# A change to a kernel

A Trainium2 kernel in raw Bass. Each change is traced through the code before it is run; then its result is given, and at the end why.

## The inputs

The reference program's inputs, by name, type and shape:

~~~text
x: float32 [8, 512, 256]
cond_8: float32 [8, 8]
L0_cond_skill_gate: float32 [8, 256, 1024]
L0_cond_skill_up: float32 [8, 256, 1024]
L0_cond_skill_down: float32 [8, 1024, 256]
L0_cond_shared_gate: float32 [256, 1024]
L0_cond_shared_up: float32 [256, 1024]
L0_cond_shared_down: float32 [1024, 256]
L1_cond_W_base: float32 [256, 256]
L1_cond_b_base: float32 [256]
L1_cond_As: float32 [8, 16, 256]
L1_cond_Bs: float32 [8, 256, 16]
~~~

## The kernel

This version passes the check below. Parts that the changes do not touch are left out, as marked.

~~~python
from contextlib import ExitStack
import concourse.bass as bass
from concourse import mybir
ALU = mybir.AluOpType
ACT = mybir.ActivationFunctionType
AX_X = mybir.AxisListType.X
F32 = mybir.dt.float32
F32R = mybir.dt.float32r
U32 = mybir.dt.uint32
P = 128
TOP_K = 2
MOE_SCALE = 1.0 / 12
LORA_SCALE = 32.0 / 16
GATE, UP = 0, 1
S2, S3, S4, S1, A11, A22, A12 = range(7)
B11, B21, B22, T1, T2, T3, T4 = range(7)
A21, B12 = S1, T1
BLOCKS_A = [[A11, A12], [A21, A22]]
BLOCKS_B = [[B11, B12], [B21, B22]]
PRODUCTS = [(0, A11, B11, True), (2, S1, T1, True), (3, S3, T3, True), (1, S2, T2, True),
            (0, A12, B21, False), (2, S4, B22, False), (3, A22, T4, False)]
NP = len(PRODUCTS)
BANKS = [0, 2, 3, 1]
def cond_resid_kernel(nc, x, cond, skill_gate, skill_up, skill_down, shared_gate, shared_up,
                      shared_down, w_base, b_base, lora_a, lora_b, out):
    B, S, H = x.shape
    E, _, I = skill_gate.shape
    R = lora_a.shape[1]
    HC = H // P
    IC = I // P
    PAIRS = IC // 2
    PW = 2 * P
    TT = S // P
    K = TOP_K * IC
    Q = B // 2
    NU = Q * PAIRS
# ... lines 37 to 39 left out
    CONST_STEP = 4
    BW_STEP = 8
    COEF_STEP = 13
    FOLD_STEP = 9
    W_EFF_STEP = 12
    X_STEP = 10
    SEVEN = [3, 5, 7]
    NS = len(SEVEN)
    HS = S // 2
    with ExitStack() as ctx:
        def sb(name, shape, dt=F32):
            return ctx.enter_context(nc.sbuf_tensor(name, shape, dt))
        def psum(name):
            return ctx.enter_context(nc.psum_tensor(name, [P, 512], F32))
        def sem(name):
            return ctx.enter_context(nc.semaphore(name))
# ... lines 56 to 58 left out
        inner_s = [sb(f"inner_{n}", [P, 4, S], F32R) for n in ("hi", "lo")]
        raw01 = sb("raw01", [P, 2, 6 * PW])
        xbuf = sb("xbuf", [P, 12 * PW])
        post = sb("post", [P, 11 * S])
        stage = sb("stage", [P, 2, HC * S])
# ... lines 64 to 90 left out
        xt_dram = nc.dram_tensor("xt_scratch", [B, P, HC * S], F32, kind="Internal").ap()
        sh_dram = nc.dram_tensor("sh_scratch", [B, P, HC * S], F32, kind="Internal").ap()
        LO = 2 * NP * P
        def left(j, hl, part, n):
            at = hl * LO + (part * NP + n) * P
            return wide[:, j, at:at + P]
        def lefts(j, hl, parts, n0, n1):
            v = wide[:, j, hl * LO:(hl + 1) * LO].rearrange("p (g n c) -> p g n c", g=2, n=NP)
            return v[:, parts, n0:n1, :]
        def left_c(hl, part, c):
            at = hl * LO + (part * NP + S1 + 2 * c) * P
            return wide[:, 0, at:at + 2 * P]
        def shared_down_of(hl, j, p, m):
            at = ((hl * PAIRS + j) * 2 + p) * H + m * P
            return sh_dn[:, at:at + P]
        def shared_down_pair(hl, j):
            at = (hl * PAIRS + j) * 2 * H
            return sh_dn[:, at:at + 2 * H]
        def right(q, hl, n):
            at = (hl * NP + n) * S
            return xc[q % 2][:, at:at + S]
        def xt(r, c):
            at = (r * HC + c) * S
            return xbuf[:, at:at + S]
# ... lines 115 to 122 left out
        i_t = [post[:, (7 + n) * S:(8 + n) * S] for n in range(4)]
        raw = [raw01[:, 0, :], raw01[:, 1, :], xbuf[:, 0:6 * PW], xbuf[:, 6 * PW:12 * PW]]
        def raw_gu(slot):
            return raw[slot][:, 0:4 * PW]
        def raw_dn(slot):
            return raw[slot][:, 4 * PW:6 * PW]
        def raw4(j):
            return raw[j % 2][:, 0:4 * PW].rearrange("p (g n c) -> p g n c", g=2, n=4)
        def raw_part(slot, part):
            return raw[slot][:, part * 2 * PW:(part + 1) * 2 * PW].rearrange("p (c i) -> p c i", c=HC)
        EX = 6 * PW
        def ex_all(hl, j):
            return wide[:, j, hl * EX:(hl + 1) * EX]
        def ex_gu_all(hl, j):
            return wide[:, j, hl * EX:hl * EX + 4 * PW]
        def ex_dn_all(hl, j):
            return wide[:, j, hl * EX + 4 * PW:(hl + 1) * EX]
        def ex_gu(hl, j, part, c, p):
            at = hl * EX + (part * HC + c) * PW + p * P
            return wide[:, j, at:at + P]
        def ex_dn(hl, j, p, m):
            at = hl * EX + 4 * PW + p * H + m * P
            return wide[:, j, at:at + P]
        def sums_x(hl):
            return xc[1][:, hl * 1024:(hl + 1) * 1024]
        def sums_w(n_s, hl):
            at = 2048 + n_s % 2 * 2048 + hl * 1024
            return xc[1][:, at:at + 1024].rearrange("p (g n c) -> p g n c", g=2, n=4)
        def ex_left(n_s, hl, part, n):
            if n in (S1, S2, S3, S4):
                return sums_w(n_s, hl)[:, part, n, :]
            c, p = {A11: (0, 1), A12: (1, 1), A22: (1, 0)}[n]
            return ex_gu(hl, SEVEN[n_s] % PAIRS, part, c, p)
        def ex_right(par, hl, n):
            if n in (T1, T2, T3, T4):
                return sums_x(hl)[:, (n - T1) * HS:(n - T1 + 1) * HS]
            at = {B11: 0, B21: S, B22: S + HS}[n]
            return x_cur(par, hl)[:, at:at + HS]
        def x_cur(par, hl):
            return xc[0][:, par * 2048 + hl * 1024:par * 2048 + (hl + 1) * 1024]
        a_s = [xc[0][:, 4096 + n * H:4096 + (n + 1) * H] for n in range(2)]
        bw_s = [xc[0][:, 4608 + n * H:4608 + (n + 1) * H] for n in range(2)]
        w_eff_s = [xc[0][:, 5120 + n * 512:5120 + (n + 1) * 512] for n in range(2)]
        x1_s = [sh_dn[:, n * 1024:(n + 1) * 1024].rearrange("p (c s) -> p c s", c=HC) for n in range(2)]
        gelu = [g_t[0], g_t[1]]
        inner = [i_t[0], i_t[1]]
        base = post[:, 5 * S:7 * S]
        xf = post[:, 9 * S:11 * S]
        x1 = post[:, 0:2 * S]
        xf_first = xbuf[:, 4 * S:6 * S]
        o_row = stage[:, 0, :].rearrange("p (t h) -> p t h", t=TT)
        o_t = post[:, 0:2 * S].rearrange("p (m s) -> p m s", m=HC)
        o_blk = stage[:, 0, :].rearrange("p (m s) -> p m s", m=HC)
        a_nat = post[:, 0:H]
        b_nat = post[:, H:2 * H].rearrange("p (c n) -> p c n", c=HC)
        w_nat = post[:, 2 * H:4 * H].rearrange("p (c h) -> p c h", c=HC)
        t_tmp = stage[:, 0, :]
        ex_u1, ex_c21, ex_v = (post[:, n * S:(n + 1) * S] for n in range(3))
        ex_c2 = post[:, S:3 * S].rearrange("p (t n) -> p t n", t=2)
        ex_c12 = inner[1]
        gate0_landed = sem("gate0_landed")
        up0_landed = sem("up0_landed")
        dn_landed = [sem(f"dn_landed{j}") for j in range(PAIRS)]
        sh_landed = [sem(f"sh_landed{j}") for j in range(PAIRS)]
        raw_landed = [sem(f"raw_landed{j}") for j in range(PAIRS)]
        x_landed = [sem(f"x_landed{r}") for r in range(2)]
        xt_stored = [sem(f"xt_stored{r}") for r in range(2)]
        sh_stored = sem("sh_stored")
        x0_landed = sem("x0_landed")
        xf_landed = sem("xf_landed")
        base_landed = sem("base_landed")
        cond_landed = sem("cond_landed")
        lora_w_landed = sem("lora_w_landed")
        layer1_landed = sem("layer1_landed")
        out_landed = sem("out_landed")
        product_done = sem("product_done")
        turned = sem("turned")
        sh_down_done = sem("sh_down_done")
        gate_done = sem("gate_done")
# ... lines 202 to 223 left out
        w_eff_hi = sem("w_eff_hi")
        left_ready = sem("left_ready")
        sh_dn_ready = sem("sh_dn_ready")
        right_ready = sem("right_ready")
# ... lines 228 to 280 left out
        FIRST = [0, 2, 1, 3]
        FIRST_DONE = [[0, 4, 1, 5], [2, 6, 3, 7]]
        def nth(u, t):
            return 4 * u + (FIRST[t] if u == 0 else t) + 1
        def blocks(u, part, t):
            return (FIRST_DONE[part][t] if u == 0 else 8 * u + 4 * part + t) + 1
        def matrix_no(u, part):
            return 2 * (u - PAIRS) + part
        def products(u, part, n):
            return 8 * PAIRS + NP * matrix_no(u, part) + n + 1
        def rights(q, n):
            return 4 if q == 0 else 4 + NP * (q - 1) + n
        LEFT_BLOCKS = [3, 4, 6, 8]
        LEFT_SUMS = [5, 7, 9, 10]
        LAST_PARTS = [(c, slice(h * S // 2, (h + 1) * S // 2)) for c in range(2) for h in range(2)]
        SPLIT_AT = {0: 2, 2: 3, 5: 4, 6: 5, 9: 6, 10: 7, 13: 8, 14: 9}
        SUMS_AT = {2 * pr - 2: n_s for n_s, pr in enumerate(SEVEN)}
        PER_ROW = K - 2 * NS
        def whole(b, k):
            return b * PER_ROW + k - 2 * sum(2 * pr < k for pr in SEVEN)
        def seventh(b, k):
            return b * NS + sum(2 * pr < k for pr in SEVEN)
        block = ctx.enter_context(nc.Block())
        @block.sync
        def _(sp):
            sg = shared_gate.rearrange("(c p) i -> p c i", p=P)
            su = shared_up.rearrange("(c p) i -> p c i", p=P)
            sd = shared_down.rearrange("(j c p) h -> j p c h", p=P, c=2)
            def load_gate_up(j, gate_landed, up_landed):
                cols = slice(j * PW, (j + 1) * PW)
                sp.dma_start(raw_part(j % 2, GATE), sg[:, :, cols]).then_inc(gate_landed, 16)
                sp.dma_start(raw_part(j % 2, UP), su[:, :, cols]).then_inc(up_landed, 16)
            def load_down(j):
                sp.dma_start(raw_dn(j % 2).rearrange("p (c h) -> p c h", c=2), sd[j]).then_inc(dn_landed[j], 16)
            def load_routed(b, s, pairs):
                e = sp.value_load(top_e[0:1, b, s:s + 1], min_val=0, max_val=E - 1)
                gate = sk_gate[bass.ds(e, 1)].rearrange("e p c i -> (e p) c i")
                up = sk_up[bass.ds(e, 1)].rearrange("e p c i -> (e p) c i")
                down = sk_down[bass.ds(e, 1)].rearrange("e j p c h -> (e j) p c h")
                for j in pairs:
                    if s > 0:
                        sp.wait_ge(weights_ready, b * (TOP_K * PAIRS) + j + 1)
                    else:
                        sp.wait_ge(weights_ready, b * (TOP_K * PAIRS) - PAIRS + j + 1)
                    fill_slot(j, gate, up, down)
            def fill_slot(j, gate, up, down):
                cols = slice(j * PW, (j + 1) * PW)
                sp.dma_start(raw_part(j, GATE), gate[:, :, cols]).then_inc(raw_landed[j], 16)
                sp.dma_start(raw_part(j, UP), up[:, :, cols]).then_inc(raw_landed[j], 16)
                sp.dma_start(raw_dn(j).rearrange("p (c h) -> p c h", c=2), down[j]).then_inc(raw_landed[j], 16)
            def load_x_blocks(b, blk):
                rows = x[b].rearrange("(a r t) h -> r t a h", r=32, t=TT)
                for c in range(HC):
                    for g in range(4):
                        h0 = c * P + 32 * g
                        sp.dma_start(blk[32 * g:32 * (g + 1), c, :].rearrange("r (t a h) -> r t a h", t=TT, h=32),
                                     rows[:, :, :, h0:h0 + 32]).then_inc(x_landed[b % 2], 16)
            def store_xt(qn, r):
                if qn == 0:
                    sp.wait_ge(xt0_in, 2 * r + 2)
                else:
                    sp.wait_ge(xt_in, 4 * (qn - 1) + 2 * r + 2)
                sp.dma_start(xt_dram[2 * qn + r], xbuf[:, r * 2 * S:(r + 1) * 2 * S]).then_inc(xt_stored[r], 16)
            def store_shared(q):
                sp.wait_ge(acc0_out, 2 * (q + 1))
                sp.dma_start(sh_dram[2 * q], stage[:, 0, :]).then_inc(sh_stored, 16)
                sp.wait_ge(acc1_out, 2 * (q + 1))
                sp.dma_start(sh_dram[2 * q + 1], stage[:, 1, :]).then_inc(sh_stored, 16)
            sp.dma_start(x_nat, x_rows[0]).then_inc(x_landed[0], 16)
            load_gate_up(0, gate0_landed, up0_landed)
            sp.dma_start(x_nat1, x_rows[1]).then_inc(x_landed[1], 16)
            load_gate_up(1, sh_landed[1], sh_landed[1])
            load_down(0)
            sp.wait_ge(turned, 2)
            load_x_blocks(2, x_blk)
            load_down(1)
            sp.dma_start(logits[:], cond.partition_broadcast(P)).then_inc(cond_landed, 16)
            store_xt(0, 0)
            store_xt(0, 1)
            sp.wait_ge(left_ready, LEFT_BLOCKS[0])
            sp.wait_ge(s_made, 1)
            sp.wait_ge(sh_dn_ready, 1)
            load_gate_up(2, sh_landed[2], sh_landed[2])
            load_down(2)
            sp.wait_ge(turned, 4)
            load_x_blocks(3, x_blk1)
            sp.dma_start(bias[:], b_base.partition_broadcast(P)).then_inc(layer1_landed, 16)
            with nc.allow_non_contiguous_dma(reason="256 scalars"):
                sp.dma_start(bias_t[:], b_base.rearrange("(c p) -> p c", p=P)).then_inc(layer1_landed, 16)
            with nc.allow_non_contiguous_dma(reason="64 scalars, each to 16 partitions"):
                for e in range(E):
                    sp.dma_start(lora_w[e * R:(e + 1) * R, :],
                                 cond[:, e].partition_broadcast(R)).then_inc(lora_w_landed, 16)
            sp.wait_ge(left_ready, LEFT_BLOCKS[1])
            sp.wait_ge(s_made, 2)
            sp.wait_ge(sh_dn_ready, 2)
            load_gate_up(3, sh_landed[3], sh_landed[3])
            load_down(3)
            def first_expert():
                e = sp.value_load(top_e[0:1, 0, 0:1], min_val=0, max_val=E - 1)
                return (sk_gate[bass.ds(e, 1)].rearrange("e p c i -> (e p) c i"),
                        sk_up[bass.ds(e, 1)].rearrange("e p c i -> (e p) c i"),
                        sk_down[bass.ds(e, 1)].rearrange("e j p c h -> (e j) p c h"))
            for q in range(Q - 1):
                qn = q + 1
                if q > 0:
                    sp.wait_ge(xt_in, 4 * q + 2)
                    load_x_blocks(2 * qn + 1, x_blk)
                store_xt(qn, 0)
                if q > 0:
                    store_shared(q - 1)
                if qn < Q - 1:
                    sp.wait_ge(xt_in, 4 * q + (2 if q == 0 else 4))
                    load_x_blocks(2 * qn + 2, x_blk)
                store_xt(qn, 1)
                if q == 1:
                    sp.wait_ge(experts_known, 1)
                    sp.wait_ge(left_ready, LEFT_SUMS[PAIRS - 1])
                    sp.wait_ge(sh_dn_ready, PAIRS)
                    gate0, up0, down0 = first_expert()
# ... lines 401 to 415 left out
            def store_blocks(b):
                rows = out[b].rearrange("(a r t) h -> r t a h", r=32, t=TT)
                for m in range(HC):
                    sp.wait_ge(o_ready, b * 2 + m + 1)
                    for g in range(4):
                        h0 = m * P + 32 * g
                        sp.dma_start(rows[:, :, :, h0:h0 + 32],
                                     o_blk[32 * g:32 * (g + 1), m, :].rearrange("r (t a h) -> r t a h", t=TT, h=32))\
                            .then_inc(out_landed, 16)
# ... lines 425 to 468 left out
        def _(pool):
            G = nc.gpsimd
# ... lines 471 to 474 left out
            def left_sums(j):
                v = raw[j % 2][:, 0:4 * PW].rearrange("p (g c i) -> p g c i", g=2, c=HC)
                a11, a12 = v[:, :, 0, P:PW], v[:, :, 1, P:PW]
                a21, a22 = v[:, :, 0, 0:P], v[:, :, 1, 0:P]
                s1, s2, s3, s4 = (s_tmp[:, :, n, :] for n in (S1, S2, S3, S4))
                G.tensor_tensor(s1, a21, a22, ALU.add).then_inc(s1_made, 1)
                G.tensor_tensor(s3, a11, a21, ALU.subtract)
                pool.wait_ge(s1_made, 2 * j + 1)
                G.tensor_tensor(s2, s1, a11, ALU.subtract).then_inc(s1_made, 1)
                pool.wait_ge(s1_made, 2 * j + 2)
                G.tensor_tensor(s4, a12, s2, ALU.subtract).then_inc(s_made, 1)
            pool.wait_ge(up0_landed, 16)
            pool.wait_ge(left_ready, LEFT_BLOCKS[0])
            left_sums(0)
            def c22(u, part):
                m = matrix_no(u, part)
                pool.wait_ge(v_done, m + 1)
                pool.wait_ge(u1_done, m + 1)
                if part == GATE:
                    pool.wait_ge(sh_mul, 4 * u)
                else:
                    pool.wait_ge(sh_inner_hi, 4 * u)
                    pool.wait_ge(sh_inner_ready, 4 * u)
                G.tensor_tensor((g_t if part == GATE else i_t)[3], v57, u1, ALU.add).then_inc(c22_done, 1)
            for u in range(NU):
                q, j = divmod(u, PAIRS)
                qn = q + 1
                if q > 0:
                    c22(u, GATE)
                if qn < Q and j == 1:
                    pool.wait_ge(xt_in, 4 * q + 3)
# ... lines 506 to 513 left out
                if q > 0:
                    c22(u, UP)
                if qn < Q and j == 1:
                    pool.wait_ge(xt_in, 4 * q + 4)
# ... lines 518 to 520 left out
                if u < PAIRS - 1:
                    pool.wait_ge(sh_landed[u + 1], 32)
                    pool.wait_ge(left_hi, LEFT_SUMS[u])
                    pool.wait_ge(left_ready, LEFT_SUMS[u])
                    left_sums(u + 1)
            def sums_of_x(b):
                pool.wait_ge(xf_landed, b * 16 + 16)
                t1, t2, t3, t4 = (t_tmp[:, n * HS:(n + 1) * HS] for n in range(4))
                b11, b12, b21, b22 = (xf[:, n * HS:(n + 1) * HS] for n in range(4))
                G.tensor_tensor(t1, b12, b11, ALU.subtract).then_inc(ex_t1_made, 1)
                G.tensor_tensor(t3, b22, b12, ALU.subtract)
                pool.wait_ge(ex_t1_made, b * 2 + 1)
                G.tensor_tensor(t2, b22, t1, ALU.subtract).then_inc(ex_t1_made, 1)
                pool.wait_ge(ex_t1_made, b * 2 + 2)
                G.tensor_tensor(t4, b21, t2, ALU.subtract).then_inc(ex_t_made, 1)
            def sums_of_weights(b, n_s):
# ... lines 537 to 540 left out
                v = raw_gu(j).rearrange("p (g c i) -> p g c i", g=2, c=HC)
                a11, a12 = v[:, :, 0, P:PW], v[:, :, 1, P:PW]
                a21, a22 = v[:, :, 0, 0:P], v[:, :, 1, 0:P]
                s1, s2, s3, s4 = (s_tmp[:, :, n, :] for n in (S1, S2, S3, S4))
# ... lines 545 to 550 left out
            def ex_c22(b, n_s):
                st = b * NS + n_s
                pool.wait_ge(ex_v_done, st + 1)
                pool.wait_ge(ex_u1_done, st + 1)
                for part in (GATE, UP):
                    half = slice(part * HS, (part + 1) * HS)
                    last = G.tensor_tensor(ex_v[:, half], ex_v[:, half], ex_u1[:, half], ALU.add)
                last.then_inc(ex_c22_done, 1)
# ... lines 559 to 585 left out
        def _(pe):
            PASSES = [(0, 0), (0, 1), (1, 0)]
            def product(dst, left_, right_, start, stop, adds=False):
                for n, (a, b) in enumerate(PASSES):
                    last = pe.matmul(dst, left_[a], right_[b], start=start and n == 0,
                                     stop=stop and n == len(PASSES) - 1, skip_group_check=adds)
                return last
            def output(j, part, t, bank):
                for c in range(HC):
                    last = product(ring[bank][:], [left(j, hl, part, BLOCKS_A[t // 2][c]) for hl in range(2)],
                                   [right(0, hl, BLOCKS_B[c][t % 2]) for hl in range(2)], c == 0, c == HC - 1)
                last.then_inc(product_done, 1)
            def first_unit():
                for c in range(HC):
                    pe.wait_ge(left_hi, c + 1)
                    pe.wait_ge(right_hi, c + 1)
                    for i, bank in ((0, 0), (1, 2)):
                        pe.matmul(ring[bank][:], left(0, 0, GATE, BLOCKS_A[i][c]), right(0, 0, BLOCKS_B[c][0]),
                                  start=c == 0, stop=False)
                    pe.wait_ge(left_ready, c + 1)
                    for i, bank in ((0, 0), (1, 2)):
                        pe.matmul(ring[bank][:], left(0, 1, GATE, BLOCKS_A[i][c]), right(0, 0, BLOCKS_B[c][0]),
                                  start=False, stop=False)
                    pe.wait_ge(right_ready, c + 1)
                    for i, bank in ((0, 0), (1, 2)):
                        last = pe.matmul(ring[bank][:], left(0, 0, GATE, BLOCKS_A[i][c]),
                                         right(0, 1, BLOCKS_B[c][0]), start=False, stop=c == HC - 1)
                        if c == HC - 1:
                            last.then_inc(product_done, 1)
                pe.wait_ge(x_landed[1], 16)
                for c in range(HC):
                    turn(acc[1][c], x_nat1, c)
                pe.wait_ge(left_ready, LEFT_BLOCKS[0])
                output(0, UP, 0, 3)
                output(0, UP, 2, 1)
                pe.wait_ge(right_ready, 4)
                pe.wait_ge(sh_gelu, 1)
                output(0, GATE, 1, 0)
                pe.wait_ge(sh_gelu, 2)
                output(0, GATE, 3, 2)
                pe.wait_ge(sh_mul, 1)
                output(0, UP, 1, 3)
                pe.wait_ge(sh_mul, 2)
                output(0, UP, 3, 1)
            def outputs(u, part):
                for t in range(4):
                    if part == GATE and t == 0:
                        pe.wait_ge(left_ready, LEFT_BLOCKS[u])
                    if part == UP:
                        pe.wait_ge(sh_gelu, 4 * u + t + 1)
                    elif u == 1:
                        pe.wait_ge(sh_gelu if t < 2 else sh_mul, 3 + t % 2)
                    else:
                        pe.wait_ge(sh_mul, 4 * (u - 1) + t + 1)
                    output(u, part, t, BANKS[t])
            def matrix(u, part):
                q, j = divmod(u, PAIRS)
                m = matrix_no(u, part)
                if part == GATE and q == 1:
                    pe.wait_ge(left_ready, LEFT_SUMS[j])
                for n, (bank, a, b, opens) in enumerate(PRODUCTS):
                    if j == 0 and part == GATE:
                        pe.wait_ge(right_ready, rights(q, [1, 3, 4, 6, 6, 6, 7][n]))
                    if n == 0:
                        if part == UP:
                            pe.wait_ge(sh_gelu, 4 * u + 1)
                        else:
# ... lines 653 to 673 left out
                    pe.wait_ge(sh_dn_ready, j + 1)
                if u == 0 and p == 0:
                    pe.wait_ge(xt0_in, 4)
                if q > 0 and j == 0 and p == 0:
                    pe.wait_ge(acc0_out, 2 * q)
                    pe.wait_ge(acc1_out, 2 * q)
                for b in range(2):
                    pe.wait_ge(sh_inner_ready, 4 * u + 2 * p + b + 1)
                    for m in range(HC):
                        last = product(acc[b][m][:], [shared_down_of(hl, j, 1 - p, m) for hl in range(2)],
                                       [v[:, 2 * p + b, :] for v in inner_s],
                                       j == 0 and p == 0, j == PAIRS - 1 and p == 1)
                last.then_inc(sh_down_done, 1)
            def turn(dst, src, c):
                for t in range(TT):
                    last = pe.transpose(dst[:, t * P:(t + 1) * P], src[:, t, c * P:(c + 1) * P], ident[:])
                last.then_inc(turned, 1)
            pe.wait_ge(ident_ready, 1)
            for _ in range(20):
                pe.transpose(ring[3][:, 0:P], ident[:], ident[:])
            pe.wait_ge(x_landed[0], 16)
            for c in range(HC):
                turn(acc[0][c], x_nat, c)
            first_unit()
            for u in range(1, NU):
                if u < PAIRS:
                    outputs(u, GATE)
                    shared_down_part(u - 1, 0)
                    outputs(u, UP)
                    shared_down_part(u - 1, 1)
                else:
                    matrix(u, GATE)
                    shared_down_part(u - 1, 0)
                    matrix(u, UP)
                    shared_down_part(u - 1, 1)
            def project(par, k, dst, part):
                j, p = k % IC // 2, k % 2
                for c in range(HC):
                    last = product(dst[:], [ex_gu(hl, j, part, c, p) for hl in range(2)],
                                   [x_cur(par, hl)[:, c * S:(c + 1) * S] for hl in range(2)],
                                   c == 0, c == HC - 1)
                return last
            def seven_products(b, par, k, n_s):
                st = b * NS + n_s
                for n, (bank, a_, b_, opens) in enumerate(PRODUCTS):
# ... lines 719 to 729 left out
                    else:
                        pe.wait_ge(ex_v_done, st + 1)
                    for part in (GATE, UP):
                        last = product(ring[bank][:, part * HS:(part + 1) * HS],
                                       [ex_left(n_s, hl, part, a_) for hl in range(2)],
                                       [ex_right(par, hl, b_) for hl in range(2)],
                                       opens and part == GATE, True, True)
                    last.then_inc(ex_product, 1)
            def down_chunk(k):
                return 1 - k % 2 if k // 2 in SEVEN else k % 2
            def down(b, k):
                j, p = k % IC // 2, down_chunk(k)
                pe.wait_ge(inner_ready, b * K + k + 1)
                for m in range(HC):
                    last = product(ps_acc[m][:], [ex_dn(hl, j, p, m) for hl in range(2)],
                                   [v[:, k % 4, :] for v in inner_s], k == 0, k == K - 1)
                    if k == K - 1 and m < HC - 1:
                        last.then_inc(sum_done, 1)
                last.then_inc(down_done, 1)
            def fold(b):
                pe.wait_ge(bw_ready, b + 1)
                for c in range(HC):
                    last = product(ps_misc[0][:, c * H:(c + 1) * H],
                                   [v[:, c * P:(c + 1) * P] for v in a_s], [v for v in bw_s], True, True)
                last.then_inc(fold_done, 1)
            def layer1(b):
                pe.wait_ge(x1_ready, b + 1)
                pe.wait_ge(w_eff_ready, b + 1)
                for m in range(HC):
                    for c in range(HC):
                        last = product(ps_misc[m][:], [w[:, c * H + m * P:c * H + (m + 1) * P] for w in w_eff_s],
                                       [v[:, c, :] for v in x1_s], c == 0, c == HC - 1)
                    last.then_inc(l1_done, 1)
            def down_last():
                b = B - 1
                def one(m, k, hl_w, hl_x):
                    return pe.matmul(ps_acc[m][:], ex_dn(hl_w, k % IC // 2, down_chunk(k), m), inner_s[hl_x][:, k % 4, :],
                                     start=False, stop=k == K - 1 and (hl_w, hl_x) == (0, 1))
# ... lines 768 to 780 left out
                def one(t, c, hl_x, hl_w, start, stop):
                    return pe.matmul(last_bank[t][:, 0:H], x1_s[hl_x][:, c, t * P:(t + 1) * P],
                                     w_eff_s[hl_w][:, c * H:(c + 1) * H], start=start, stop=stop)
# ... lines 784 to 801 left out
            def turn_constants():
                pe.wait_ge(layer1_landed, 6 * 16)
                for c in range(HC):
                    for o in range(HC):
                        pe.transpose(ps_misc[0][:, c * H + o * P:c * H + (o + 1) * P],
                                     w_nat[:, o, c * P:(c + 1) * P], ident[:])
                for o in range(HC):
                    last = pe.transpose(ps_misc[1][:, o * P:(o + 1) * P], b_nat[:, o, :], ident[:])
                last.then_inc(turned_w, 1)
            def row(b, par, first):
                pe.wait_ge(x_ready, b + 1)
                for k in range(K):
# ... lines 814 to 832 left out
                    else:
                        pe.wait_ge(u1_done, 2 * (NU - PAIRS))
                    project(par, k, ring[k % 2], GATE).then_inc(gate_done, 1)
                    if behind_seven:
                        pe.wait_ge(ex_c_done, 2 * st - 1 + k % 2)
                    elif k >= 2:
                        pe.wait_ge(mul_done, whole(b, k - 1))
                    else:
                        pe.wait_ge(c_done, 4 * (NU - PAIRS) - 1 + k)
                    project(par, k, ring[2 + k % 2], UP).then_inc(up_done, 1)
                    if k == 1 and first:
                        shared_down_part(NU - 1, 0)
# ... lines 845 to 873 left out
        def _(act):
            def take_hi(dst, src):
                return nc.scalar.copy(dst, src)
            def gelu_of(dst, src):
                return nc.scalar.activation(dst, src, ACT.Gelu_apprx_tanh)
            def split_left(j):
                act.wait_ge(sh_landed[j], 32)
                take_hi(lefts(j, 0, slice(0, 2), S1, A12 + 1), raw4(j)).then_inc(left_hi, 1)
            def split_sums(j):
                act.wait_ge(s_made, j + 1)
                act.wait_ge(product_done, 8 * (j + 1))
                take_hi(lefts(j, 0, slice(0, 2), S2, S1 + 1), s_tmp).then_inc(left_hi, 1)
            def split_shared_down(j):
                act.wait_ge(dn_landed[j], 16)
                take_hi(shared_down_pair(0, j), raw_dn(j % 2)).then_inc(sh_dn_hi, 1)
            def take_xt(idx, bank):
                act.wait_ge(turned, idx + 1)
                act.wait_ge(right_ready, idx + 1)
                nc.scalar.copy(xt(idx // 2, idx % 2), bank[:]).then_inc(xt0_in, 1)
            def split_right(qn, n, src):
                if qn > 0 and n == B11:
                    if qn > 1:
                        act.wait_ge(product_done, products(PAIRS * (qn - 1) - 1, UP, NP - 1)
                                    if qn > 2 else 8 * PAIRS)
                if qn > 0 and n in (B11, B21, B22):
                    act.wait_ge(xt_in, 4 * (qn - 1) + (1 if n == B11 else 2 if n == B21 else 4))
                take_hi(right(qn, 0, n), src).then_inc(right_hi, 1)
            def split_routed_gu(b, s, j, freed, count):
                act.wait_ge(raw_landed[j], b * (48 * TOP_K) + 48 * (s + 1))
                act.wait_ge(freed, count)
                take_hi(ex_gu_all(0, j), raw_gu(j))
            def split_routed_dn(j):
                take_hi(ex_dn_all(0, j), raw_dn(j)).then_inc(weights_hi, 1)
            def split_routed(b, s, j, freed, count):
                act.wait_ge(raw_landed[j], b * (48 * TOP_K) + 48 * (s + 1))
                act.wait_ge(freed, count)
                take_hi(ex_all(0, j), raw[j]).then_inc(weights_hi, 1)
            act.wait_ge(ident_ready, 1)
            gelu_of(table[:], ident[:, 0:1])
            def inner_part(u, t):
                act.wait_ge(sh_mul, nth(u, t))
                if u > 0 and t % 2 == 0:
                    act.wait_ge(sh_down_done, 2 * (u - 1) + t // 2 + 1)
                take_hi(inner_s[0][:, t, :], i_t[t]).then_inc(sh_inner_hi, 1)
            def gelu_block(u, t, bank):
                act.wait_ge(product_done, blocks(u, GATE, t))
                if u > 0:
                    act.wait_ge(sh_mul, nth(u - 1, t))
                gelu_of(g_t[t], ring[bank][:]).then_inc(sh_gelu, 1)
            def copy_out(u, part):
                m = matrix_no(u, part)
                for n, to, bank in ((0, u1, 0), (1, v57, 2)):
                    act.wait_ge(product_done, products(u, part, n))
                    if n == 0 and m > 0:
                        act.wait_ge(c_done, 2 * m)
                        act.wait_ge(c22_done, m)
                    nc.scalar.copy(to, ring[bank][:]).then_inc(copied, 1)
            def gelu_sums(u):
                m = matrix_no(u, GATE)
                act.wait_ge(product_done, products(u, GATE, 4))
                act.wait_ge(sh_mul, 4 * (u - 1) + 1)
                gelu_of(g_t[0], ring[0][:]).then_inc(sh_gelu, 1)
                for t in range(1, 4):
                    if t < 3:
                        act.wait_ge(c_done, 2 * m + t)
                    else:
                        act.wait_ge(c22_done, m + 1)
                    gelu_of(g_t[t], g_t[t]).then_inc(sh_gelu, 1)
            def acc0_to_stage(q):
                act.wait_ge(sh_down_done, 2 * PAIRS * (q + 1))
                if q < Q - 1:
                    act.wait_ge(right_ready, rights(q + 1, NP))
                else:
                    act.wait_ge(sh_stored, 32 * q)
                for m in range(HC):
                    nc.scalar.copy(stage[:, 0, m * S:(m + 1) * S], acc[0][m][:]).then_inc(acc0_out, 1)
            v0 = raw[0][:, 0:4 * PW].rearrange("p (g c i) -> p g c i", g=2, c=HC)
            act.wait_ge(gate0_landed, 16)
            take_hi(left_c(0, 0, 0), v0[:, 0, 0, :]).then_inc(left_hi, 1)
            act.wait_ge(turned, 1)
            split_right(0, B11, acc[0][0][:])
            take_hi(left_c(0, 0, 1), v0[:, 0, 1, :]).then_inc(left_hi, 1)
            act.wait_ge(turned, 2)
            split_right(0, B21, acc[0][1][:])
            act.wait_ge(up0_landed, 16)
            take_hi(lefts(0, 0, slice(1, 2), S1, A12 + 1), raw4(0)[:, 1:2]).then_inc(left_hi, 1)
            take_xt(0, acc[0][0])
            gelu_block(0, 0, 0)
            gelu_block(0, 2, 2)
            act.wait_ge(turned, 3)
            split_right(0, B12, acc[1][0][:])
            act.wait_ge(turned, 4)
            split_right(0, B22, acc[1][1][:])
            split_left(1)
            take_xt(1, acc[0][1])
            gelu_block(0, 1, 0)
            split_shared_down(0)
            gelu_block(0, 3, 2)
            take_xt(2, acc[1][0])
            take_xt(3, acc[1][1])
# ... lines 974 to 976 left out
            for u in range(1, NU):
# ... lines 978 to 988 left out
                else:
                    copy_out(u, GATE)
                    inner_part(u - 1, 2)
                    inner_part(u - 1, 3)
# ... lines 993 to 1009 left out
                if q > 0:
                    copy_out(u, UP)
                inner_part(u, 0)
                if more and j == 2:
# ... lines 1014 to 1026 left out
                if u in (NU - PAIRS, NU - 3):
                    jr = u - (NU - PAIRS)
                    split_routed_gu(0, 0, jr, product_done, products(u, UP, NP - 1))
                if j == 0:
                    acc0_to_stage(q - 1)
            inner_part(NU - 1, 2)
            inner_part(NU - 1, 3)
            def add_bias(b):
                for m in range(HC):
                    act.wait_ge(l1_done, b * 2 + m + 1)
                    nc.scalar.activation(o_t[:, m, :], ps_misc[m][:], ACT.Identity, bias=bias_t[:, m:m + 1])\
                        .then_inc(o_t_done, 1)
            def layer1_hi(b):
                for c in range(HC):
                    act.wait_ge(x1_done, b * 2 + c + 1)
                    take_hi(x1_s[0][:, c, :], x1[:, c * S:(c + 1) * S]).then_inc(x1_hi, 1)
            def split_sums_x(b, first):
                act.wait_ge(ex_t_made, b + 1)
                if first:
                    act.wait_ge(product_done, products(NU - 1, UP, NP - 1))
                else:
                    act.wait_ge(ex_product, b * (NP * NS))
                take_hi(sums_x(0), t_tmp).then_inc(ex_t_hi, 1)
            def split_sums_w(b, n_s):
                st = b * NS + n_s
                act.wait_ge(ex_s_made, st + 1)
                act.wait_ge(ex_product, st * NP)
                take_hi(sums_w(n_s, 0), s_tmp).then_inc(ex_s_hi, 1)
# ... lines 1055 to 1067 left out
            def ex_gelu_of(b, k, n_s):
                st = b * NS + n_s
                act.wait_ge(ex_product, st * NP + 5)
                act.wait_ge(mul_done, whole(b, k))
                gelu_of(gelu[0][:, 0:HS], ring[0][:, 0:HS]).then_inc(ex_gelu, 1)
                act.wait_ge(ex_c_done, 2 * st + 1)
                gelu_of(gelu[0][:, HS:S], ex_c12[:, 0:HS]).then_inc(ex_gelu, 1)
                act.wait_ge(ex_c_done, 2 * st + 2)
                act.wait_ge(ex_c22_done, st + 1)
                gelu_of(gelu[1].rearrange("p (t n) -> p t n", t=2), ex_c2[:, :, 0:HS]).then_inc(ex_gelu, 1)
            def ex_inner_hi(b, k, n_s):
                st = b * NS + n_s
                for i in range(2):
                    act.wait_ge(ex_mul, 3 * st + 2 + i)
                    act.wait_ge(down_done, b * K + k + i - 3)
                    take_hi(inner_s[0][:, k % 4 + i, :], inner[i]).then_inc(inner_hi, 1)
            def row(b, par, first, last):
                def split_pair(k):
                    pr = SPLIT_AT[k]
                    if pr >= 2 * PAIRS:
                        if not last:
                            split_routed(b + 1, 0, pr - 2 * PAIRS, down_done, b * K + 2 * pr - 6)
                    elif pr >= PAIRS:
                        split_routed(b, 1, pr - PAIRS, down_done, b * K + 2 * pr - 6)
                    elif first:
                        split_routed(b, 0, pr, product_done, products(NU - PAIRS + pr, UP, NP - 1))
                    else:
                        split_routed(b, 0, pr, down_done, b * K + 2 * pr - 6)
# ... lines 1096 to 1152 left out
            for n, (c, cols) in enumerate(LAST_PARTS):
                act.wait_ge(x1_done, (B - 1) * 2 + n + 1)
                take_hi(x1_s[0][:, c, cols], x1[:, c * S:(c + 1) * S][:, cols]).then_inc(x1_hi, 1)
        @block.vector
        def _(dve):
            V = nc.vector
            def take_lo(dst, src, hi):
                return V.tensor_tensor(dst, src, hi.bitcast(F32), ALU.subtract)
            def split_left(j):
                dve.wait_ge(left_hi, LEFT_BLOCKS[j])
                take_lo(lefts(j, 1, slice(0, 2), S1, A12 + 1), raw4(j), lefts(j, 0, slice(0, 2), S1, A12 + 1))\
                    .then_inc(left_ready, 1)
            def split_sums(j):
                dve.wait_ge(left_hi, LEFT_SUMS[j])
                take_lo(lefts(j, 1, slice(0, 2), S2, S1 + 1), s_tmp, lefts(j, 0, slice(0, 2), S2, S1 + 1))\
                    .then_inc(left_ready, 1)
            def split_shared_down(j):
                dve.wait_ge(sh_dn_hi, j + 1)
                take_lo(shared_down_pair(1, j), raw_dn(j % 2), shared_down_pair(0, j)).then_inc(sh_dn_ready, 1)
            def split_right(qn, n, src, done):
                dve.wait_ge(right_hi, done)
                take_lo(right(qn, 1, n), src, right(qn, 0, n)).then_inc(right_ready, 1)
            def turn_x(qn, r):
                dve.wait_ge(x_landed[r], 16 + 128 * qn)
                if qn > 1:
                    dve.wait_ge(right_hi, rights(qn - 1, NP))
                    dve.wait_ge(right_ready, rights(qn - 1, NP))
                dve.wait_ge(xt_stored[r], 16 * qn)
                blk = x_blk1 if qn == 1 and r == 1 else x_blk
                for c in range(HC):
                    V.transpose(xt(r, c), blk[:, c, :]).then_inc(xt_in, 1)
            def split_routed(b, s, j):
                dve.wait_ge(weights_hi, b * (TOP_K * PAIRS) + PAIRS * s + j + 1)
                last = take_lo(ex_all(1, j), raw[j], ex_all(0, j))
                if s * PAIRS + j not in SEVEN:
                    last.then_inc(weights_ready, 1)
            def mul_block(u, t, bank):
                dve.wait_ge(sh_gelu, nth(u, t))
                dve.wait_ge(product_done, blocks(u, UP, t))
                if u > 0:
                    dve.wait_ge(sh_inner_hi, 4 * (u - 1) + t + 1)
                V.tensor_tensor(i_t[t], g_t[t], ring[bank][:], ALU.mult).then_inc(sh_mul, 1)
            def sums(u, part):
                m = matrix_no(u, part)
                dve.wait_ge(product_done, products(u, part, 2))
                dve.wait_ge(copied, 2 * m + 2)
                V.tensor_tensor(v57, ring[3][:], v57, ALU.add).then_inc(v_done, 1)
                dve.wait_ge(product_done, products(u, part, 3))
                V.tensor_tensor(u1, ring[1][:], u1, ALU.add).then_inc(u1_done, 1)
            def off_diagonals(u, part):
                m = matrix_no(u, part)
                dve.wait_ge(u1_done, m + 1)
                for n in range(2):
                    to = (g_t if part == GATE else i_t)[1 + n]
                    dve.wait_ge(product_done, products(u, part, 5 + n))
                    if part == UP:
                        dve.wait_ge(sh_inner_hi, 4 * (u - 1) + 2 + n)
                    V.tensor_tensor(to, ring[2 + n][:], u1, ALU.add).then_inc(c_done, 1)
            def shared_mul(u, t):
                dve.wait_ge(sh_gelu, 4 * u + t + 1)
                m = matrix_no(u, UP)
                if t == 0:
                    dve.wait_ge(product_done, products(u, UP, 4))
                    dve.wait_ge(sh_inner_hi, 4 * (u - 1) + 1)
                    V.tensor_tensor(i_t[0], g_t[0], ring[0][:], ALU.mult).then_inc(sh_mul, 1)
# ... lines 1218 to 1223 left out
            def inner_part(u, t):
                dve.wait_ge(sh_inner_hi, 4 * u + t + 1)
                take_lo(inner_s[1][:, t, :], i_t[t], inner_s[0][:, t, :]).then_inc(sh_inner_ready, 1)
            def acc1_to_stage(q):
                dve.wait_ge(sh_down_done, 2 * PAIRS * (q + 1))
                if q == 0:
                    dve.wait_ge(left_hi, LEFT_SUMS[PAIRS - 1])
                else:
                    dve.wait_ge(sh_stored, 32 * q)
                for m in range(HC):
                    V.tensor_copy(stage[:, 1, m * S:(m + 1) * S], acc[1][m][:]).then_inc(acc1_out, 1)
            def route():
                dve.wait_ge(cond_landed, 16)
                for b in range(B):
                    last = V.max(top[:, b], logits[:, b])
                last.then_inc(routed, 1)
                dve.wait_ge(routed, 1)
                V.tensor_tensor(shifted[:], top[:], top[:, :, 0:1].to_broadcast([P, B, 8]), ALU.subtract)\
                    .then_inc(routed, 1)
                for b in range(B):
                    last = V.max_index(top_e[:, b], top[:, b], logits[:, b])
                last.then_inc(experts_known, 1)
# ... lines 1246 to 1269 left out
            dve.wait_ge(left_hi, 1)
            take_lo(left_c(1, 0, 0), v0[:, 0, 0, :], left_c(0, 0, 0)).then_inc(left_ready, 1)
            split_right(0, B11, acc[0][0][:], 1)
            dve.wait_ge(left_hi, 2)
            take_lo(left_c(1, 0, 1), v0[:, 0, 1, :], left_c(0, 0, 1)).then_inc(left_ready, 1)
            split_right(0, B21, acc[0][1][:], 2)
            dve.wait_ge(left_hi, 3)
            take_lo(lefts(0, 1, slice(1, 2), S1, A12 + 1), raw4(0)[:, 1:2], lefts(0, 0, slice(1, 2), S1, A12 + 1))\
                .then_inc(left_ready, 1)
            split_right(0, B12, acc[1][0][:], 3)
            split_right(0, B22, acc[1][1][:], 4)
# ... lines 1281 to 1350 left out
            def layer1_constants():
                dve.wait_ge(a_hi, 1)
                take_lo(a_s[1], a_nat, a_s[0]).then_inc(a_ready, 1)
                dve.wait_ge(turned_w, 1)
                V.tensor_copy(b_t[:], ps_misc[1][:, 0:H]).then_inc(b_t_done, 1)
                V.tensor_copy(w_id[:], ps_misc[0][:]).then_inc(w_turned, 1)
                dve.wait_ge(w_turned, 1)
                for c in range(HC):
                    d = w_id[:, c * H + c * P:c * H + (c + 1) * P]
                    V.tensor_tensor(d, d, ident[:], ALU.add).then_inc(w_id_done, 1)
            def layer1_sum(b):
                dve.wait_ge(base_ready, b + 1)
                for m in range(HC):
                    if m < HC - 1:
                        dve.wait_ge(sum_done, b + 1)
                    else:
                        dve.wait_ge(down_done, b * K + K)
                    V.tensor_tensor(x1[:, m * S:(m + 1) * S], ps_acc[m][:], base[:, m * S:(m + 1) * S],
                                    ALU.add).then_inc(x1_done, 1)
            def layer1_lo(b):
                dve.wait_ge(x1_hi, b * 2 + 2)
                take_lo(x1_s[1], x1.rearrange("p (c s) -> p c s", c=HC), x1_s[0]).then_inc(x1_ready, 1)
            def turn_output(b):
                dve.wait_ge(out_landed, b * 128)
                dve.wait_ge(o_t_done, b * 2 + 2)
                V.transpose(stage[:, 0, :], post[:, 0:2 * S]).then_inc(o_ready, 2)
            def split_sums_x(b):
                dve.wait_ge(ex_t_hi, b + 1)
                take_lo(sums_x(1), t_tmp, sums_x(0)).then_inc(ex_t_ready, 1)
            def split_sums_w(b, n_s):
                dve.wait_ge(ex_s_hi, b * NS + n_s + 1)
                take_lo(sums_w(n_s, 1), s_tmp, sums_w(n_s, 0)).then_inc(weights_ready, 1)
            def ex_inner(par, s, to, g, up):
                V.scalar_tensor_tensor(out=to, in0=g, scalar=coef_now[:, par, s:s + 1], in1=up,
                                       op0=ALU.mult, op1=ALU.mult).then_inc(ex_mul, 1)
# ... lines 1386 to 1413 left out
                def split_pair(k):
                    pr = SPLIT_AT[k]
                    if pr < 2 * PAIRS:
                        split_routed(b, pr // PAIRS, pr % PAIRS)
                    elif not last:
                        split_routed(b + 1, 0, pr - 2 * PAIRS)
# ... lines 1420 to 1476 left out
            def last_lo(n):
                c, cols = LAST_PARTS[n]
                dve.wait_ge(x1_hi, (B - 1) * 2 + n + 1)
                take_lo(x1_s[1][:, c, cols], x1[:, c * S:(c + 1) * S][:, cols], x1_s[0][:, c, cols])\
                    .then_inc(x1_ready, 1)
# ... lines 1482 to 1487 left out
            for c in range(HC):
# ... lines 1489 to 1492 left out
                for half in range(2):
                    cols = LAST_PARTS[2 * c + half][1]
                    V.tensor_tensor(x1[:, c * S:(c + 1) * S][:, cols], ps_acc[c][:, cols],
                                    base[:, c * S:(c + 1) * S][:, cols], ALU.add).then_inc(x1_done, 1)
                if c == 0:
                    last_lo(0)
# ... lines 1499 to 1505 left out
_INS = ["x", "cond_8", "L0_cond_skill_gate", "L0_cond_skill_up", "L0_cond_skill_down", "L0_cond_shared_gate",
        "L0_cond_shared_up", "L0_cond_shared_down", "L1_cond_W_base", "L1_cond_b_base", "L1_cond_As",
        "L1_cond_Bs"]
def kernel(**inputs):
# ... lines 1510 to 1515 left out
    for name in _INS:
        a = _np.ascontiguousarray(inputs[name])
        arrays[f"in_{name}_dram"] = a
        args.append(nc.dram_tensor(f"in_{name}_dram", a.shape, _mybir.dt.from_np(a.dtype), kind="ExternalInput").ap())
    shape = inputs["x"].shape
    args.append(nc.dram_tensor("out_0_dram", shape, _mybir.dt.float32, kind="ExternalOutput").ap())
# ... lines 1522 to 1525 left out
~~~

## The check

Each version is built for the chip and then run in the instruction-level simulator with its race detector on. The run must end, and the outputs must be finite and agree with the reference within bounds. A version can fail by a data race, a semaphore race, a deadlock, NaN or inf, wrong values, a read of memory that it has not written, or a refusal by the build. The simulator fills memory that was never written with NaN and refuses most reads of bytes that still belong to an earlier tile. The race detector takes semaphore waits and drains, with what follows from them, as order. Queue order serves between TensorE's matmuls and transposes, except in the row-tile case below; on another engine it does not order a compute instruction's write after an earlier compute instruction's read, whatever the distance. It also counts as data races, when nothing orders them, two engines on one PSUM bank and 32-partition quadrant, reads included; two matmuls from different row tiles of one tiling mode into one bank and quadrant; and two Pool instructions in which different Q7 cores both read or both write the same 16 partitions, the cores being counted from each operand's start partition. A wait on an engine's compute instruction covers its earlier compute instructions. Most reads of SBUF or PSUM bytes last written under another tensor's name are refused, padding included.

## Change 1, to the kernel above

~~~diff
--- before.py
+++ after.py
@@ -180,7 +180,7 @@
         ex_u1, ex_c21, ex_v = (post[:, n * S:(n + 1) * S] for n in range(3))
         ex_c2 = post[:, S:3 * S].rearrange("p (t n) -> p t n", t=2)
         ex_c12 = inner[1]
-        gate0_landed = sem("gate0_landed")
+        gate0_landed = [sem(f"gate0_landed{c}") for c in range(HC)]
         up0_landed = sem("up0_landed")
         dn_landed = [sem(f"dn_landed{j}") for j in range(PAIRS)]
         sh_landed = [sem(f"sh_landed{j}") for j in range(PAIRS)]
@@ -306,10 +306,10 @@
             sg = shared_gate.rearrange("(c p) i -> p c i", p=P)
             su = shared_up.rearrange("(c p) i -> p c i", p=P)
             sd = shared_down.rearrange("(j c p) h -> j p c h", p=P, c=2)
-            def load_gate_up(j, gate_landed, up_landed):
+            def load_gate_up(j):
                 cols = slice(j * PW, (j + 1) * PW)
-                sp.dma_start(raw_part(j % 2, GATE), sg[:, :, cols]).then_inc(gate_landed, 16)
-                sp.dma_start(raw_part(j % 2, UP), su[:, :, cols]).then_inc(up_landed, 16)
+                sp.dma_start(raw_part(j % 2, GATE), sg[:, :, cols]).then_inc(sh_landed[j], 16)
+                sp.dma_start(raw_part(j % 2, UP), su[:, :, cols]).then_inc(sh_landed[j], 16)
             def load_down(j):
                 sp.dma_start(raw_dn(j % 2).rearrange("p (c h) -> p c h", c=2), sd[j]).then_inc(dn_landed[j], 16)
             def load_routed(b, s, pairs):
@@ -347,9 +347,11 @@
                 sp.wait_ge(acc1_out, 2 * (q + 1))
                 sp.dma_start(sh_dram[2 * q + 1], stage[:, 1, :]).then_inc(sh_stored, 16)
             sp.dma_start(x_nat, x_rows[0]).then_inc(x_landed[0], 16)
-            load_gate_up(0, gate0_landed, up0_landed)
+            for c in range(HC):
+                sp.dma_start(raw_part(0, GATE)[:, c, :], sg[:, c, 0:PW]).then_inc(gate0_landed[c], 16)
+            sp.dma_start(raw_part(0, UP), su[:, :, 0:PW]).then_inc(up0_landed, 16)
             sp.dma_start(x_nat1, x_rows[1]).then_inc(x_landed[1], 16)
-            load_gate_up(1, sh_landed[1], sh_landed[1])
+            load_gate_up(1)
             load_down(0)
             sp.wait_ge(turned, 2)
             load_x_blocks(2, x_blk)
@@ -360,7 +362,7 @@
             sp.wait_ge(left_ready, LEFT_BLOCKS[0])
             sp.wait_ge(s_made, 1)
             sp.wait_ge(sh_dn_ready, 1)
-            load_gate_up(2, sh_landed[2], sh_landed[2])
+            load_gate_up(2)
             load_down(2)
             sp.wait_ge(turned, 4)
             load_x_blocks(3, x_blk1)
@@ -374,7 +376,7 @@
             sp.wait_ge(left_ready, LEFT_BLOCKS[1])
             sp.wait_ge(s_made, 2)
             sp.wait_ge(sh_dn_ready, 2)
-            load_gate_up(3, sh_landed[3], sh_landed[3])
+            load_gate_up(3)
             load_down(3)
             def first_expert():
                 e = sp.value_load(top_e[0:1, 0, 0:1], min_val=0, max_val=E - 1)
@@ -612,11 +614,11 @@
                                          right(0, 1, BLOCKS_B[c][0]), start=False, stop=c == HC - 1)
                         if c == HC - 1:
                             last.then_inc(product_done, 1)
+                pe.wait_ge(left_ready, LEFT_BLOCKS[0])
+                output(0, UP, 0, 3)
                 pe.wait_ge(x_landed[1], 16)
                 for c in range(HC):
                     turn(acc[1][c], x_nat1, c)
-                pe.wait_ge(left_ready, LEFT_BLOCKS[0])
-                output(0, UP, 0, 3)
                 output(0, UP, 2, 1)
                 pe.wait_ge(right_ready, 4)
                 pe.wait_ge(sh_gelu, 1)
@@ -689,7 +691,7 @@
                     last = pe.transpose(dst[:, t * P:(t + 1) * P], src[:, t, c * P:(c + 1) * P], ident[:])
                 last.then_inc(turned, 1)
             pe.wait_ge(ident_ready, 1)
-            for _ in range(20):
+            for _ in range(13):
                 pe.transpose(ring[3][:, 0:P], ident[:], ident[:])
             pe.wait_ge(x_landed[0], 16)
             for c in range(HC):
@@ -948,10 +950,11 @@
                 for m in range(HC):
                     nc.scalar.copy(stage[:, 0, m * S:(m + 1) * S], acc[0][m][:]).then_inc(acc0_out, 1)
             v0 = raw[0][:, 0:4 * PW].rearrange("p (g c i) -> p g c i", g=2, c=HC)
-            act.wait_ge(gate0_landed, 16)
+            act.wait_ge(gate0_landed[0], 16)
             take_hi(left_c(0, 0, 0), v0[:, 0, 0, :]).then_inc(left_hi, 1)
             act.wait_ge(turned, 1)
             split_right(0, B11, acc[0][0][:])
+            act.wait_ge(gate0_landed[1], 16)
             take_hi(left_c(0, 0, 1), v0[:, 0, 1, :]).then_inc(left_hi, 1)
             act.wait_ge(turned, 2)
             split_right(0, B21, acc[0][1][:])
~~~

### Trace

1. Hunks in order.
 - `gate0_landed` becomes a list of HC = 2 semaphores, one more than before.
 - `load_gate_up(j)` loses its semaphore arguments; both DMAs increment `sh_landed[j]`.
 - The first load becomes two gate DMAs (one per c, on `gate0_landed[c]`) and one up DMA on `up0_landed`, into `raw01[:, 0, 0:1024]`.
 - Calls for j = 1, 2, 3 take the new signature.
 - PE: `output(0, UP, 0, 3)` and its wait move above the `x_landed[1]` wait and the two `turn(acc[1][c], ...)`. This touches `ring[3]`, `acc[1]`, `product_done` and `turned`.
 - Warm-up transposes into `ring[3][:, 0:P]` go from 20 to 13.
 - ACT waits `gate0_landed[0]` before the c = 0 copy and `gate0_landed[1]` before the c = 1 copy.

2. Shapes of the new DMAs. HC = 2, so H = 256, and PW = 256. `raw_part(0, GATE)` is `raw[0][:, 0:512]` viewed as (c i) with i = 256. The destination `[:, c, :]` is [128, 256] at columns 256c, and the source `sg[:, c, 0:PW]` is [128, 256]. Old `cols` for j = 0 was `slice(0, PW)`, so the same bytes land. Both partition dims are 128, in dim 0. The up DMA likewise matches the old j = 0 call. The two gate destinations, 0:256 and 256:512, do not overlap. The shapes and coverage agree.

3. Semaphore counts. Each `gate0_landed[c]` gets one increment of 16 from one DMA, and each waiter asks for 16. The Trainium skill says that only the full 16 of a DMA's completion means all data landed, and that sharing one semaphore between DMAs in flight is the danger; here each gate DMA has its own. `up0_landed` gets 16 from one DMA. `sh_landed[1..3]` get 16 + 16, and both `split_left` and Pool wait 32, the full sum. `sh_landed[0]` gets nothing; `split_left(0)` and Pool's `sh_landed[u + 1]` for u = 0 would be the suspects. u + 1 starts at 1, and the printed ACT start calls `split_left(1)`, with block 0 handled by explicit copies. No printed line waits on `sh_landed[0]`.

4. Does any reader of the gate columns now run before its own half landed? ACT's first copy reads `v0[:, 0, 0, :]`, part GATE, c = 0, columns 0:256: exactly the bytes of `gate0_landed[0]`. Its second reads `v0[:, 0, 1, :]`, columns 256:512, after `gate0_landed[1]`. DVE's `take_lo(left_c(1, 0, 0), ...)` waits `left_hi` 1, which follows the first copy; the c = 1 form waits `left_hi` 2, which follows the second. Pool's `left_sums(0)` reads all 1024 columns after `up0_landed` 16 and `left_ready` 3. That third `left_ready` comes after DVE's wait on `left_hi` 3, which ACT issues behind both gate waits. Both halves are covered through that chain.

5. Overwrite of slot 0. `load_gate_up(2)` writes the same raw slot after `left_ready` 3, `s_made` 1 and `sh_dn_ready` 1. The readers are ACT's copies (below `left_hi` 3), DVE's subtracts (`left_ready` 3) and Pool (`s_made` 1, whose increment is on the last of its four instructions). The chain also follows the landing of both gate DMAs, so there is no write against write either.

6. PE move: are the operands of `output(0, UP, 0, 3)` ready? With t = 0 it reads `BLOCKS_A[0] = [A11, A12]` of part UP, hi and lo, and B11 and B21, hi and lo. UP hi is written by `take_hi(lefts(0, 0, slice(1, 2), S1, A12 + 1), ...)`, indices 3 to 6, so A11 = 4 and A12 = 6 are inside. UP lo is written by the matching `take_lo`, the third `left_ready`. The wait `left_ready` LEFT_BLOCKS[0] = 3 moved along with the call. B11 and B21 lo are `right_ready` 1 and 2; `first_unit` waited `right_ready` c + 1 = 2 in its last trip, and their hi parts precede them through `right_hi`. All operands are written.

7. Could the new order deadlock? PE now needs `left_ready` 3 before it gives `turned` 3 and 4. On ACT, the order up to `left_hi` 3 is gate 0, `turned` 1, B11, gate 1, `turned` 2, B21, `up0_landed`, UP copy. None needs `turned` 3. On DVE, the third `left_ready` stands before `split_right(0, B12, ..., 3)`, the first line needing `turned` 3. SP issues the gate, up and `x_nat1` loads before its first wait, `turned` 2. Next on ACT stand `take_xt(0)` (`right_ready` 1) and the two gelus (`product_done` 1 and 2, both given by the c = 1 loop), then `turned` 3. PE then waits `x_landed[1]`, already issued. `store_xt(0, 0)` blocks SP on `xt0_in` 2, but PE needs no later SP load for `turned` 4. There is no cycle.

8. Do counter meanings shift? `product_done`: gate t0, gate t2, up t0, up t2 remain 1, 2, 3, 4, agreeing with `FIRST_DONE`. `turned`: the acc[0] pair gives 1 and 2, the acc[1] pair 3 and 4; the products do not increment it.

9. Did anything use `product_done` 3 as proof that the acc[1] transposes had finished reading `x_nat1`? That implication is lost. The early consumer of count 3 is `mul_block(0, 0)`, which writes `i_t[0]`. On DVE the multiply needs `sh_gelu` and product 3, and its call is not printed; the printed subtracts of B12 and B22 wait `right_hi` 3 and 4, behind ACT's `turned` 4. A multiply placed after them is ordered behind the transposes. It cannot stand before the first `left_c` subtract, because the products need that. `x_blk1` is filled only after `turned` 4. ACT's gelus 1 and 2 precede the transposes in both versions, so they gain no new freedom. The address of `x_nat1` is left out, but no printed write lost its order with it.

10. PSUM. `ring[3]` receives the 13 warm-up transposes and then the six matmuls of UP t0, all on PE. The Trainium skill says MATMULs start and complete in program order, and the operands are full 128-row tiles. Opening with `start` clears the bank's bits, so stale warm-up data is overwritten. ACT and DVE meanwhile read `acc[0]` and `ring[0]`/`ring[2]`; DVE's read of `ring[3]` waits for product 3. The transposes into `acc[1]` still precede B12's read through `turned` 3. No new bank pair arises.

11. Warm-up of 13 instead of 20: the results are not read, and no semaphore counts them. The builder gains one semaphore; a list index replaces every printed use of the old name.

12. Forecast: no fault was found. The riskiest new access is PE's earlier UP product, closed by `pe.wait_ge(left_ready, LEFT_BLOCKS[0])` moving with it and by `right_ready` 2; next is Pool's read of both gate halves, closed by `left_ready` 3. What remains is unseen aliasing of `x_nat1`. The version is expected to pass.

Verdict before the run: it passes the check (chance of passing: 93 in 100).

### Result

The version passed the check.

## Why change 1 passed

A near version failed with a semaphore race:

~~~text
SemaphoreRace: Activation (I-4764) waits for semaphore $100 gate0_landed >= 16, which can be met by SP (I-53) (incremented it to 16) and also by SP (I-54) (incremented it to 32): on hardware the wait may pass after either.
~~~

From that version to this one:

~~~diff
--- before.py
+++ after.py
@@ -181,5 +181,5 @@
         ex_c2 = post[:, S:3 * S].rearrange("p (t n) -> p t n", t=2)
         ex_c12 = inner[1]
-        gate0_landed = sem("gate0_landed")
+        gate0_landed = [sem(f"gate0_landed{c}") for c in range(HC)]
         up0_landed = sem("up0_landed")
         dn_landed = [sem(f"dn_landed{j}") for j in range(PAIRS)]
@@ -349,5 +349,5 @@
             sp.dma_start(x_nat, x_rows[0]).then_inc(x_landed[0], 16)
             for c in range(HC):
-                sp.dma_start(raw_part(0, GATE)[:, c, :], sg[:, c, 0:PW]).then_inc(gate0_landed, 16)
+                sp.dma_start(raw_part(0, GATE)[:, c, :], sg[:, c, 0:PW]).then_inc(gate0_landed[c], 16)
             sp.dma_start(raw_part(0, UP), su[:, :, 0:PW]).then_inc(up0_landed, 16)
             sp.dma_start(x_nat1, x_rows[1]).then_inc(x_landed[1], 16)
@@ -951,9 +951,9 @@
                     nc.scalar.copy(stage[:, 0, m * S:(m + 1) * S], acc[0][m][:]).then_inc(acc0_out, 1)
             v0 = raw[0][:, 0:4 * PW].rearrange("p (g c i) -> p g c i", g=2, c=HC)
-            act.wait_ge(gate0_landed, 16)
+            act.wait_ge(gate0_landed[0], 16)
             take_hi(left_c(0, 0, 0), v0[:, 0, 0, :]).then_inc(left_hi, 1)
             act.wait_ge(turned, 1)
             split_right(0, B11, acc[0][0][:])
-            act.wait_ge(gate0_landed, 32)
+            act.wait_ge(gate0_landed[1], 16)
             take_hi(left_c(0, 0, 1), v0[:, 0, 1, :]).then_inc(left_hi, 1)
             act.wait_ge(turned, 2)
~~~

The change splits the first gate load into two DMAs so that ACT can start on c = 0 before c = 1 lands. The weak place is ACT's first wait, ahead of `take_hi(left_c(0, 0, 0), v0[:, 0, 0, :])`.

In the near version both DMAs incremented one `gate0_landed`, and ACT waited 16 before the first copy and 32 before the second. The message says that the wait for 16 can be met by SP I-53, which took the count to 16, and also by I-54, which took it to 32. A count of 16 therefore does not name the c = 0 bytes.

The DMA skill page gives the same rule: two DMAs in flight need separate semaphores where a wait is for less than their sum, because early engine completions of one can fill another's count. It reports stale data from this in one trn2 test program; this kernel was not run on a chip.

Here `.then_inc(gate0_landed[c], 16)` gives each DMA its own semaphore, and `act.wait_ge(gate0_landed[0], 16)` and `act.wait_ge(gate0_landed[1], 16)` each need one DMA's full 16. The kernel before the change used one DMA for both halves, so its single semaphore had one source.

The moved product keeps `pe.wait_ge(left_ready, LEFT_BLOCKS[0])`, and `first_unit` has already waited `right_ready` 2.

The trace in hindsight. The forecast was right. Step 3 decided it: each `gate0_landed[c]` has "one increment of 16 from one DMA", and it names sharing one semaphore between DMAs in flight as the danger, which is the near version's fault. Step 4 ties each copy to its own bytes.

Step 9 is false where it says "ACT's gelus 1 and 2 precede the transposes in both versions". The gelus wait only on `product_done` 1 and 2, and the transposes into `acc[1]` wait on `x_landed[1]` (and now follow `left_ready` 3); no printed line orders either pair.

Step 9 also left the address of `x_nat1` open, a left-out line; the pass settles that doubt for the simulator only.

To carry over. When one load is split into several DMAs so that a consumer can start on the first part, check that each part has its own semaphore, or that the later part's increment is ordered after the wait or after the increments it counts, since otherwise a lower threshold on a shared one does not say which DMA landed.
